# A change to a kernel

A Trainium2 kernel in raw Bass for eight cores. Each change is traced through the code before it is run; then its result is given, and at the end why.

## The inputs

From the reference program:

~~~python
kernel_name = 'mk_vit_tower_d1_tok_img1024_r4_29ede4'
~~~

The reference program's inputs, by name, type and shape, before any split over the cores:

~~~text
x: float32 [32, 3, 256, 256]
L0_tok_scharr: float32 [2, 1, 3, 3]
L0_attn_Wq: float32 [256, 1024]
L0_attn_Wk: float32 [256, 1024]
L0_attn_Wv: float32 [256, 1024]
L0_attn_W_pre_th: float32 [16, 16]
L0_attn_W_post_th: float32 [16, 16]
L0_attn_mem_k: float32 [16, 4, 64]
L0_attn_mem_v: float32 [16, 4, 64]
L0_attn_head_scale_params: float32 [1, 16, 1, 1]
L0_attn_Wg: float32 [256, 1024]
L0_attn_bg: float32 [1024]
L0_attn_Wo: float32 [1024, 256]
L0_ffn_w1: float32 [256, 1024]
L0_ffn_b1: float32 [1024]
L0_ffn_w2: float32 [1024, 256]
L0_ffn_b2: float32 [256]
~~~

## The kernel

This version passes the check below. Parts that the changes do not touch are left out, as marked.

~~~python
from contextlib import ExitStack
import concourse.bass as bass
from concourse import mybir
F32 = mybir.dt.float32
ALU = mybir.AluOpType
ACT = mybir.ActivationFunctionType
AXIS = mybir.AxisListType
P = 128
GRAY = (0.2989, 0.587, 0.114)
LN_EPS = 1e-5
NORM_EPS = 1e-12
QK_SCALE = 10.0
TOPK = 64
MASKED = -1e30
AHEAD = 2
WARM_UP = 10
TAKEN = -3e38
FIRST_SCHEDULE = {
    0: (("cur", "softmax"), ("first", "first_k", 1, 0), ("first", "first_sum_q", 1), ("first", "first_k", 1, 1),
        ("first", "first_turn_q", 1)),
    1: (("cur", "softmax"), ("first", "first_sum_k", 1), ("first", "dots1", 0, 4), ("first", "first_turn_k", 1),
        ("first", "dots1", 4, 6)),
    2: (("cur", "softmax"), ("first", "dots1", 6, 16)),
    3: (("cur", "softmax"), ("first", "weights", 0), ("first", "first_k_rows", 1)),
    4: (("cur", "softmax"), ("next", "load_x"), ("cur", "v", 0, 1)),
    5: (("cur", "softmax"), ("cur", "keep_h"), ("cur", "gate", 0, 1), ("cur", "v", 1, 3)),
    6: (("next", "gray"), ("cur", "softmax")),
    7: (("cur", "gate", 1, 2), ("cur", "softmax"), ("cur", "v", 3, 5), ("cur", "gate", 2, 3),
        ("next", "edges", 0, 1), ("cur", "gate", 3, 4)),
    8: (("cur", "softmax"), ("next", "edges", 1, 2), ("next", "moments"), ("next", "norm1"), ("next", "xn_t")),
    9: (("cur", "softmax"), ("next", "q", 0, 2)),
    10: (("cur", "softmax"), ("next", "q", 2, 4), ("next", "k", 0, 1)),
    11: (("next", "sum_q"), ("cur", "softmax"), ("next", "k", 1, 2), ("next", "turn_q"), ("next", "k", 2, 4),
        ("next", "root_q", 1, 2), ("next", "root_q", 0, 1), ("next", "sum_k")),
    12: (("next", "turn_k"), ("next", "root_k", 0, 2), ("cur", "softmax"), ("next", "dots1", 0, 12), ("next", "k_rows"),
        ("next", "dots1", 12, 16)),
    13: (("next", "dots0", 0, 2), ("cur", "softmax"), ("next", "dots0", 2, 4), ("first", "scale_wo", 0),
        ("next", "dots0", 4, 8)),
    14: (("cur", "softmax"),),
    15: (("cur", "softmax"),),
}
SCHEDULE = {
    0: (("prev", "values", 0, 3), ("cur", "softmax"), ("prev", "values", 3, 4), ("prev", "gate_heads", 0, 3),
        ("prev", "move_h"), ("prev", "gate_heads", 3, 4), ("next", "load_x"), ("cur", "v", 0, 1), ("next", "gray")),
    1: (("cur", "v", 1, 4), ("cur", "softmax"), ("cur", "keep_h")),
    2: (("cur", "softmax"), ("cur", "v", 4, 5), ("next", "edges", 0, 1)),
    3: (("cur", "softmax"), ("next", "edges", 1, 2)),
    4: (("cur", "gate", 0, 1), ("cur", "softmax"), ("next", "moments"), ("cur", "gate", 1, 2), ("next", "norm1"),
        ("cur", "gate", 2, 4), ("next", "xn_t")),
    5: (("cur", "softmax"),),
    6: (("prev", "project"), ("cur", "softmax")),
    7: (("cur", "softmax"), ("next", "q", 0, 1)),
    8: (("prev", "add_project"), ("next", "q", 1, 3), ("cur", "softmax"), ("prev", "norm2"), ("next", "q", 3, 4)),
    9: (("cur", "softmax"), ("next", "k", 0, 1), ("next", "sum_q")),
    10: (("next", "turn_q"), ("next", "root_q", 1, 2), ("next", "root_q", 0, 1), ("cur", "softmax"), ("next", "k", 1, 4)),
    11: (("cur", "softmax"), ("next", "sum_k"), ("prev", "xn2_t"), ("next", "turn_k"), ("next", "root_k", 0, 1)),
    12: (("cur", "softmax"), ("prev", "add_b2"), ("prev", "ffn_up", 0, 1), ("next", "dots1", 0, 8),
        ("next", "root_k", 1, 2), ("next", "dots1", 8, 16)),
    13: (("cur", "softmax"), ("next", "k_rows"), ("next", "dots0", 0, 4), ("prev", "ffn_up", 1, 2),
        ("next", "dots0", 4, 8)),
    14: (("cur", "softmax"), ("prev", "ffn_up", 2, 4)),
    15: (("prev", "ffn_down", 0, 2), ("cur", "softmax"), ("prev", "add_output")),
}
LAST_SCHEDULE = {
    0: (("prev", "values", 0, 1), ("prev", "gate_heads", 0, 1), ("prev", "values", 1, 2),
        ("prev", "gate_heads", 1, 2), ("cur", "softmax"), ("prev", "values", 2, 4), ("cur", "v", 0, 1)),
    1: (("prev", "gate_heads", 2, 3), ("cur", "softmax")),
    2: (("cur", "softmax"), ("prev", "move_h"), ("prev", "gate_heads", 3, 4)),
    3: (("cur", "keep_h"), ("cur", "gate", 0, 1), ("cur", "softmax")),
    4: (("cur", "softmax"), ("cur", "gate", 1, 2), ("cur", "v", 1, 2), ("cur", "gate", 2, 3), ("cur", "v", 2, 4)),
    5: (("cur", "softmax"),),
    6: (("cur", "softmax"), ("prev", "project")),
    7: (("prev", "add_project"), ("cur", "softmax")),
    8: (("cur", "v", 4, 5), ("cur", "softmax")),
    9: (("cur", "softmax"),),
    10: (("cur", "softmax"), ("prev", "norm2")),
    11: (("cur", "gate", 3, 4), ("own", "own_values", 0), ("prev", "xn2_t"), ("prev", "add_b2"), ("cur", "softmax")),
    12: (("cur", "softmax"), ("own", "own_project", 0)),
    13: (("own", "own_norm", 0), ("cur", "softmax"), ("prev", "ffn_up", 0, 4), ("prev", "ffn_down", 0, 1)),
    14: (("cur", "softmax"), ("prev", "ffn_down", 1, 2), ("own", "own_xn_t", 0), ("prev", "add_output"),
        ("own", "own_b2", 0)),
    15: (("own", "own_up", 0), ("own", "own_down", 0), ("cur", "softmax")),
}
OWN_STEPS = ("own_values", "own_project", "own_norm", "own_xn_t", "own_b2", "own_up", "own_down")
FIRST_STEPS = (("first_edges", 0), ("first_moments", 0), ("first_norm", 0), ("first_edges", 1), ("first_xn_t", 0),
               ("first_moments", 1), ("first_q", 0, 0), ("first_q", 0, 1), ("first_norm", 1), ("first_k", 0, 0),
               ("first_sum_q", 0), ("first_k", 0, 1), ("mem_k", 0), ("first_turn_q", 0), ("first_xn_t", 1),
               ("first_sum_k", 0), ("first_q", 1, 0), ("first_turn_k", 0), ("dots0", 0, 8), ("first_k_rows", 0),
               ("first_q", 1, 1))
class Tally:
    def __init__(self, eng):
        self.eng, self.seen = eng, {}
    def __call__(self, sem, events=1):
        self.seen[sem.name] = (sem, self.seen.get(sem.name, (sem, 0))[1] + events)
        return self.seen[sem.name][1]
    def peek(self, sem, events=1):
        return self.seen.get(sem.name, (sem, 0))[1] + events
def vit_layer(nc, x, scharr, Wq, Wk, Wv, W_pre, W_post, mem_k, mem_v, head_scale, Wg, bg, Wo, w1, b1, w2, b2, out):
    B, C, N, D = x.shape
    H, MEM, DH = mem_k.shape
    HD = H * DH
    KT = D // P
    TT = N // P
    FT = HD // P
    WF = w1.shape[1] // P
    J = MEM + N
    R = P // H
    NB = N // R
    NP = NB // 2
    J0 = MEM + P
    I1 = P - R
    REST = J - 2 * P
    assert H * R == P and TT == 2 and KT == 2 and 2 * DH == P and WF == FT == 8 and 0 < REST <= R
    def cols(b):
        return MEM + R * (b + 1)
    ORDER = [p for n in range(NP // 2) for p in (NP - 1 - n, n)]
    LAST_ORDER = ORDER[:5] + [6, 4, 7, 2, 5, 3, 9, 11, 8, 10, 12]
    assert NP == 16 and sorted(LAST_ORDER) == sorted(ORDER)
    FIRST_ORDER = [2, 6, 4, 3, 0, 5, 1, 15, 13, 14, 11, 12, 9, 10, 8, 7]
    assert sorted(FIRST_ORDER) == sorted(ORDER) and FIRST_ORDER[-1] == ORDER[-1] and LAST_ORDER[:AHEAD + 2] == ORDER[:AHEAD + 2]
    def later(s, n, order):
        return ((s + n) % NP, order if s + n < NP else ORDER)
    def before(s, order):
        return (s - 1, order) if s else (NP - 1, ORDER)
    def new_tile(s, order):
        return all((p < NP // 2) != (order[s] < NP // 2) for p in order[:s])
    def score_parts(p):
        n = cols(2 * p + 1)
        return [(0, (0, 1), n)] if 2 * n <= 512 else [(0, (0,), n - R), (n - R, (1,), n)]
    def negated(p):
        return any(plan(2 * p + k)[0] == "low" for k in range(2))
    def plan(b):
        n = cols(b)
        if n <= TOPK:
            return "all", 0, 0
        drop = n - TOPK
        low = drop // 8 + 1
        return ("low", low, drop % 8) if low < 8 else ("top", TOPK // 8, 7)
    with ExitStack() as ctx:
        def sb(name, shape):
            return ctx.enter_context(nc.sbuf_tensor(name, shape, F32))
        def sem(name):
            return ctx.enter_context(nc.semaphore(name))
# ... lines 144 to 166 left out
        xn_t = sb("xn_t", [P, KT, J])
        xn2_t = sb("xn2_t", [P, KT, N])
        out_sb = xn2_t
        q_t = sb("q_t", [P, FT, N])
        k_t = sb("k_t", [P, FT, J])
        v_sb = sb("v_sb", [P, 2, HD])
        gate_t = sb("gate_t", [P, FT, N])
        wide = sb("wide", [P, FT, N])
        dots0 = sb("dots0", [P, H, J0])
        dots1 = sb("dots1", [P, H, J])
        by_row = sb("by_row", [P, 2, 2, J])
        scores = sb("scores", [P, 4, 2, J])
# ... lines 179 to 187 left out
        shift = sb("shift", [P, 2, TT])
        root_q = sb("root_q", [P, TT, H])
        root_k = sb("root_k", [P, TT, H])
        k_rows = sb("k_rows", [P, N])
        top8 = sb("top8", [P, 2, 2, 8])
        cut8 = sb("cut8", [P, 2, 2, 8])
# ... lines 194 to 203 left out
        sum_rows = {"q": x_in[:, 1, 0], "k": x_in[:, 1, 1]}
        mix_in = dots1[:, 7, 0:2 * H].rearrange("p (n h) -> p n h", h=H)
        head_scale_in = xn2_t[:, 0, 0:FT]
        head_scale_all = xn2_t[:, 0, H:2 * H]
        bias_in = dots1[0:2 * FT, 4, 0:P]
        gray_w = dots1[:, 8, 0:1]
        roots = {"q": root_q, "k": root_k}
        v_rest = edge_hi[0:REST, :]
        pt_rest = edge_lo[0:REST].rearrange("p a b c -> p (a b c)")[:, 0:H * R].rearrange("p (h r) -> p h r", h=H)
        banks = [ctx.enter_context(nc.psum_tensor(f"bank{i}", [P, 512], F32)) for i in range(4)]
        score_ps = [ctx.enter_context(nc.psum_tensor(f"score_ps{i}", [P, 512], F32)) for i in range(2)]
        pt_ps = [ctx.enter_context(nc.psum_tensor(f"pt_ps{i}", [P, 512], F32)) for i in range(2)]
# ... lines 216 to 272 left out
        out_stored = sem("out_stored")
        by_row_here = [sem(f"by_row_here{i}") for i in range(2)]
        by_row_scaled = [sem(f"by_row_scaled{i}") for i in range(2)]
        by_row_free = [sem(f"by_row_free{i}") for i in range(2)]
# ... lines 277 to 287 left out
        ONE_BANK = ("project", "xn_t", "xn2_t", "sum_q", "sum_k", "turn_q", "turn_k", "k_rows", "own_project", "own_xn_t", "own_down")
        TWO_BANKS = ("first_edges", "own_values", "own_up")
        CHUNKS = ("values", "v", "gate", "edges", "q", "k", "dots1", "dots0", "ffn_up")
        HALF_BANK = ("first_q", "first_k")
        TILE_BANK = ("mem_k", "first_xn_t", "first_sum_q", "first_sum_k", "first_turn_q", "first_turn_k", "first_k_rows")
        def units(whose, step, *part):
            if step in ONE_BANK or step == "ffn_down" and part[0] == 0:
                return [step]
            if step in TWO_BANKS:
                return [f"{step}.{n}" if whose == "own" else f"{step}.{part[0]}.{n}" for n in range(2)]
            if step in TILE_BANK:
                return [f"{step}.{part[0]}"]
            if step in HALF_BANK:
                return [f"{step}.{part[0]}.{part[1]}"]
            return [f"{'first_' if whose == 'first' else ''}{step}.{n}" for n in range(*part)] if step in CHUNKS else []
        def rotate(steps, among=(0, 1, 2, 3)):
            names = [u for step in steps for u in units(*step)]
            return {u: among[n % len(among)] for n, u in enumerate(names)}
        def slots(schedule):
            return [step for s in range(NP) for step in schedule[s]]
        FILL = [("first", *step) for step in FIRST_STEPS]
        TAIL = [("own", step, 1) for step in OWN_STEPS]
        BANK = {}
        def bank(u):
            return banks[BANK[u]]
        def run(prologue, background, core, after=None):
            def steps(todo, i):
                for whose, step, *part in todo:
                    background(step, None if whose == "first" else i, *part)
            def batch(first, last, i):
                order, schedule = (FIRST_ORDER, FIRST_SCHEDULE) if first else (LAST_ORDER, LAST_SCHEDULE) if last else (ORDER, SCHEDULE)
                BANK.update(rotate(slots(schedule)))
                for s in range(NP):
                    core(s, order, first, last)
                    steps(schedule[s], i)
            BANK.update(rotate(FILL))
            prologue()
            steps(FILL, None)
            core(None, FIRST_ORDER, True, False)
            batch(True, False, 0)
            for i in range(1, B - 1):
# ... lines 329 to 333 left out
        def hurried(step, t):
            return step == "first_norm" or step == "own_norm" and t == TT - 1
        def load_halo(eng, image):
            for dx in range(3):
                lo, hi = max(0, 1 - dx), min(D, D + 1 - dx)
                eng.dma_start(halo[dx:dx + 3 * C - 2:3, :, lo:hi], image[:, P - 1:P + 1, lo + dx - 1:hi + dx - 1]
                              ).then_inc(halo_here, 16)
        @block.sync
        def _(sp):
            tally = Tally(sp)
            def prologue():
                for r in range(2):
                    sp.sem_inc(by_row_free[r], 1)
                with nc.allow_non_contiguous_dma(reason="weights of a few hundred words, once"):
                    sp.dma_start(dots1[:, 3, 0:18],
                                   scharr.rearrange("a b c d -> (a b c d)").partition_broadcast(P)).then_inc(loaded_filters, 16)
                    sp.wait_ge(zeroed, tally(zeroed))
# ... lines 351 to 372 left out
            def regroup(s, order):
                r = s % 2
                p = order[s]
                if new_tile(s, order):
                    sp.wait_ge(dots_ready, tally(dots_ready))
                sp.wait_ge(by_row_free[r], tally(by_row_free[r]))
                n = cols(2 * p + 1)
                for k in range(2):
                    b = 2 * p + k
                    src = dots0 if b < NB // 2 else dots1
                    i0 = R * (b % (NB // 2))
                    sp.dma_start(by_row[:, r, k, 0:n], src[i0:i0 + R, :, 0:n]).then_inc(by_row_here[r], 16)
            def background(step, i, lo=0, hi=1):
                if step == "load_x":
                    sp.wait_ge(halo_free, tally(halo_free))
                    load_halo(sp, x[i + 1])
                if step == "own_down":
                    sp.wait_ge(out_ready, tally(out_ready))
                    sp.dma_start(out[i, P * lo:P * lo + P], h_new[:, lo]).then_inc(out_stored, 16)
                if step == "add_output":
                    sp.wait_ge(out_ready, tally(out_ready))
                    sp.dma_start(out[i - 1].rearrange("(t p) d -> p t d", p=P), out_sb[:]).then_inc(out_stored, 16)
            def core(s, order, first, last):
                if s is None:
                    for n in range(AHEAD + 2):
                        regroup(n, order)
                elif s + AHEAD + 2 < NP or not last:
                    regroup(*later(s, AHEAD + 2, order))
            run(prologue, background, core)
        @block.gpsimd
        def _(pool):
            tally = Tally(pool)
            def chain(ins):
                ins.then_inc(pool_step, 1)
                pool.wait_ge(pool_step, tally(pool_step))
            def make_gray():
                pool.wait_ge(x_here, tally(x_here, 16))
                inner = gray[:, :, 1:D + 1]
                chain(pool.tensor_scalar(inner, x_in[:, 0], GRAY[0], 1.0, ALU.mult, ALU.mult))
                for c in (1, 2):
                    chain(pool.tensor_scalar(x_in[:, c], x_in[:, c], GRAY[c], 1.0, ALU.mult, ALU.mult))
                    chain(pool.tensor_tensor(inner, inner, x_in[:, c], ALU.add))
                pool.sem_inc(gray_ready, 1)
                pool.sem_inc(x_used, 1)
# ... lines 417 to 469 left out
            def normalise_prepare(w, t0=0, t1=TT):
                pool.wait_ge(mv_ready, tally(mv_ready, t1 - t0))
                rs, sh = rstd[:, w, t0:t1], shift[:, w, t0:t1]
                chain(pool.tensor_scalar(rs, mv[:, w, t0:t1, 1], LN_EPS, 1.0, ALU.add, ALU.mult))
                chain(pool.tensor_tensor(rs, rs, power[:].to_broadcast([P, t1 - t0]), ALU.pow))
                chain(pool.tensor_tensor(sh, mv[:, w, t0:t1, 0], rs, ALU.mult))
                chain(pool.tensor_scalar(sh, sh, -1.0, 1.0, ALU.mult, ALU.mult))
                pool.sem_inc(rstd_ready, 1)
            def inverse_root(norms):
                chain(pool.tensor_scalar(norms, norms, NORM_EPS * NORM_EPS, 1.0, ALU.max, ALU.mult))
                chain(pool.tensor_tensor(norms, norms, power[:].to_broadcast([P, H]), ALU.pow))
            def spread_root(t):
                inverse_root(root_k[:, t])
                chain(pool.tensor_scalar(k_spread[:, t].rearrange("p (r h) -> p r h", h=H),
                                         root_k[:, t].unsqueeze(1).to_broadcast([P, R, H]), 1.0, 1.0, ALU.mult, ALU.mult))
            def mask_future(s, order):
                pool.wait_ge(scores_copied, tally(scores_copied))
                for k in range(2):
                    n = cols(2 * order[s] + k)
                    own = scores[:, s % 4, k, n - R:n]
                    pool.tensor_tensor(own, own, future[:], ALU.subtract if negated(order[s]) else ALU.add).then_inc(scores_ready, 1)
            def scale_rows(s, order):
                r = s % 2
                n = cols(2 * order[s] + 1)
                if s == 0 or order is FIRST_ORDER and new_tile(s, order):
                    pool.wait_ge(k_rows_ready, tally(k_rows_ready))
                pool.wait_ge(by_row_here[r], tally(by_row_here[r], 32))
                keys = by_row[:, r, :, MEM:n]
                ins = pool.tensor_tensor(keys, keys, k_rows[:, 0:n - MEM].unsqueeze(1).to_broadcast([P, 2, n - MEM]), ALU.mult)
# ... lines 499 to 504 left out
            def core(s, order, first, last):
                if s is None:
                    scale_rows(0, order)
                    for n in range(AHEAD):
                        scale_rows(n + 1, order)
                        mask_future(n, order)
                    return
                if s + AHEAD < NP or not last:
                    mask_future(*later(s, AHEAD, order))
                if s + AHEAD + 1 < NP or not last:
                    scale_rows(*later(s, AHEAD + 1, order))
# ... lines 516 to 576 left out
        def _(pe):
            tally = Tally(pe)
            holder = {}
            def take_bank(u):
                holder[BANK[u]] = u
                pe.wait_ge(bank_free[BANK[u]], tally(bank_free[BANK[u]]))
                return bank(u)
            def copied(u):
                if holder[BANK[u]] == u:
                    pe.wait_ge(bank_free[BANK[u]], tally.peek(bank_free[BANK[u]]))
            def prologue():
                for k in range(2):
                    pe.sem_inc(score_free[k], 1)
                    pe.sem_inc(pt_free[k], 1)
                for i in range(4):
                    pe.sem_inc(bank_free[i], 1)
                pe.wait_ge(warm_ready, tally(warm_ready))
                for n in range(WARM_UP):
                    pe.matmul(score_ps[0][:, 0:D], warm[:, 0:P], warm, start=True, stop=True)
            def constants():
                pe.wait_ge(const_pe, tally(const_pe))
                ps = take_bank("mem_k.0")
                pe.transpose(ps[:, H * MEM:H * MEM + 2 * FT], bias_in, ident[0:2 * FT, 0:2 * FT])
                pe.transpose(ps[:, 0:H * MEM], dots0[0:H * MEM, 0, 0:P], ident[0:H * MEM, 0:H * MEM]
                             ).then_inc(pe_act[BANK["mem_k.0"]], 1)
            def score_products(s, order):
                r = s % 2
                p = order[s]
                pe.wait_ge(by_row_scaled[r], tally(by_row_scaled[r]))
                pe.wait_ge(score_free[r], tally(score_free[r]))
                for at, ks, n in score_parts(p):
                    mm = pe.matmul(score_ps[r][:, at:at + len(ks) * n], pre_mix[:], by_row[:, r, ks[0]:ks[-1] + 1, 0:n],
                                   start=True, stop=True)
                mm.then_inc(score_full[r], 1)
            def post_products(s, order):
                for k in range(2):
                    b = 2 * order[s] + k
                    n = cols(b)
                    pe.wait_ge(mix_ready, tally(mix_ready))
                    pe.wait_ge(pt_free[k], tally(pt_free[k]))
                    tiles = [(j, min(j + P, n)) for j in range(0, n, P)]
                    for t, (j0, j1) in enumerate(tiles):
                        last_mm = pe.matmul(pt_ps[k][0:j1 - j0, P * t:P * t + P], probs[:, s % 2, k, j0:j1], mix_n[:, s % 2, k, :],
                                            start=True, stop=True)
                    last_mm.then_inc(pt_full[k], 1)
            def core(s, order, first, last):
                if s is None:
                    for n in range(AHEAD):
                        score_products(n, order)
                    return
                if not (s == 0 and first):
                    post_products(*before(s, order))
                if s + AHEAD < NP or not last:
                    score_products(*later(s, AHEAD, order))
# ... lines 631 to 645 left out
            def project():
                for g in range(FT // 2):
                    copied(f"values.{g}")
                ps = take_bank("project")
                for t in range(TT):
                    for f in range(FT):
                        mm = pe.matmul(ps[:, D * t:D * t + D], heads_t[:, f, P * t:P * t + P], wo_sb[:, f, :],
                                       start=(f == 0), stop=(f == FT - 1))
                mm.then_inc(pe_dve[BANK["project"]], 1)
            def features(name, w, src, lo, hi):
                for u in range(lo, hi):
                    ps = take_bank(f"{name}.{u}")
                    for e in range(2):
                        f = 2 * u + e
                        for c in range(KT):
                            mm = pe.matmul(ps[:, N * e:N * e + N], w[:, c, P * f:P * f + P], src[:, c],
                                           start=(c == 0), stop=(c == KT - 1))
                    mm.then_inc(pe_act[BANK[f"{name}.{u}"]], 1)
            def sums_of_squares(u, of, t0, t1):
                ps = take_bank(u)
                toks = slice(P * t0, P * t1)
                for half in range(2):
                    sel = head_sel[:, 2 - 2 * half:34 - 2 * half]
                    for g in range(4):
                        mm = pe.matmul(ps[32 * g:32 * g + 32, toks], sel, squares[of][:, 4 * half + g, toks],
                                       start=(half == 0), stop=(half == 1))
                mm.then_inc(pe_act[BANK[u]], 1)
            def turn_sums(u, of, t0, t1):
                pe.wait_ge(sum_rows_ready, tally(sum_rows_ready))
                ps = take_bank(u)
                for t in range(t0, t1):
                    mm = pe.transpose(ps[:, P * t:P * t + P], sum_rows[of][:, P * t:P * t + P], ident[:])
                mm.then_inc(pe_act[BANK[u]], 1)
            def transposes(u, dst_act):
                ps = take_bank(u)
                for c in range(KT):
                    for t in range(TT):
                        mm = pe.transpose(ps[:, N * c + P * t:N * c + P * t + P], xn[:, t, P * c:P * c + P], ident[:])
                mm.then_inc(dst_act[BANK[u]], 1)
            def dots(name, t, heads, n):
                ps = take_bank(name)
                for at, h in enumerate(heads):
                    rows = slice(DH * (h % 2), DH * (h % 2) + DH)
                    mm = pe.matmul(ps[:, n * at:n * at + n], q_t[rows, h // 2, P * t:P * t + P], k_t[rows, h // 2, 0:n],
                                   start=True, stop=True)
                mm.then_inc(pe_act[BANK[name]], 1)
# ... lines 692 to 710 left out
            def own_product(u, src, w, t, before_it):
                ps = take_bank(u)
                for f in range(FT):
                    if f % (FT // 2) == 0:
                        copied(f"{before_it}.{2 * f // FT}")
                    mm = pe.matmul(ps[:, 0:D], src[:, f, P * t:P * t + P], w[:, f, :], start=(f == 0), stop=(f == FT - 1))
                mm.then_inc(pe_dve[BANK[u]], 1)
            def background(step, i, lo=0, hi=1):
# ... lines 719 to 722 left out
                if step in ("own_xn_t", "first_xn_t"):
                    here = xn_ready if step == "own_xn_t" and lo == 0 else xn_tile
                    pe.wait_ge(here, tally(here))
                    u = f"{step}.{lo}" if step == "first_xn_t" else step
# ... lines 727 to 741 left out
                if step == "own_down":
                    own_product(step, q_t, w2_sb, lo, "own_up")
                if step == "dots1":
                    for h in range(lo, hi):
                        copied(f"first_k.1.{h // 8}" if i is None else f"k.{h // 4}")
                        dots(f"first_dots1.{h}" if i is None else f"dots1.{h}", 1, [h], J)
                if step == "values":
                    values(lo, hi)
# ... lines 750 to 766 left out
                if step == "gate":
                    features("gate", wg_sb, xn_t[:, :, MEM:J], lo, hi)
                if step == "xn2_t":
                    pe.wait_ge(xn_ready, tally(xn_ready, 2))
                    transposes("xn2_t", pe_act)
                if step == "edges":
                    if lo == 0:
                        pe.wait_ge(gray_ready, tally(gray_ready))
                        pe.wait_ge(halo_here, tally(halo_here, 16 * 3))
                    for k in range(lo, hi):
# ... lines 777 to 782 left out
                        mm.then_inc(pe_act[BANK[f"edges.{k}"]], 1)
                if step == "ffn_up":
                    if lo == 0:
                        copied("xn2_t")
                    features("ffn_up", w1_sb, xn2_t, lo, hi)
                if step == "xn_t":
                    pe.wait_ge(xn_ready, tally(xn_ready, 2))
                    transposes("xn_t", pe_act)
                if step == "ffn_down":
                    if lo == 0:
                        for u in range(WF // 2):
                            copied(f"ffn_up.{u}")
                        take_bank("ffn_down")
                    ps = bank("ffn_down")
# ... lines 797 to 806 left out
                if step == "k":
                    features("k", wk_sb, xn_t[:, :, MEM:J], lo, hi)
                if step in ("sum_q", "sum_k"):
                    for n in range(FT // 2):
                        copied(f"{step[-1]}.{n}")
                    sums_of_squares(step, step[-1], 0, TT)
                if step in ("turn_q", "turn_k"):
                    turn_sums(step, step[-1], 0, TT)
                if step == "mem_k":
# ... lines 816 to 818 left out
                if step == "first_edges":
                    pe.wait_ge(gray_ready, tally(gray_ready))
                    for k in range(2):
# ... lines 822 to 825 left out
                        for dx in range(3):
                            pe.matmul(ps[:, 0:D], bands[:, k, dx, :], gray[:, lo, dx:dx + D], start=(dx == 0), stop=False)
                        if lo == 0 and k == 0:
                            pe.wait_ge(halo_w_ready, tally(halo_w_ready))
                            pe.wait_ge(halo_here, tally(halo_here, 16 * 3))
# ... lines 831 to 850 left out
                if step == "first_k_rows":
                    pe.wait_ge(k_root_ready, tally(k_root_ready))
                    u = f"{step}.{lo}"
                    pe.transpose(take_bank(u)[:, 0:P], k_spread[:, lo, :], ident[:]).then_inc(pe_act[BANK[u]], 1)
                if step == "k_rows":
                    pe.wait_ge(k_root_ready, tally(k_root_ready))
                    ps = take_bank(step)
                    for t in range(TT):
                        mm = pe.transpose(ps[:, P * t:P * t + P], k_spread[:, t, :], ident[:])
                    mm.then_inc(pe_act[BANK[step]], 1)
                if step == "dots0":
                    for u in range(lo, hi):
                        copied(f"first_k.0.{u // 4}" if i is None else f"k.{u // 2}")
                        h = 4 * (u // 2) + u % 2
                        dots(f"first_dots0.{u}" if i is None else f"dots0.{u}", 0, [h, h + 2], J0)
            run(prologue, background, core, lambda: post_products(NP - 1, LAST_ORDER))
        @block.scalar
        def _(act):
            tally = Tally(act)
            at = {}
            def full(u):
                act.wait_ge(pe_act[BANK[u]], tally(pe_act[BANK[u]]))
                return bank(u)
            def both(ins, u, ready):
                ins.then_inc(act_step, 1)
                act.wait_ge(act_step, tally(act_step))
                act.sem_inc(bank_free[BANK[u]], 1)
                act.sem_inc(ready, 1)
            def free(ins, u):
                ins.then_inc(bank_free[BANK[u]], 1)
            def halves(ps):
                return ps[:].rearrange("p (e n) -> p e n", e=2)
            def prologue():
                act.sem_inc(scores_free, 4)
                act.sem_inc(out_stored, 16)
                for t in range(TT):
                    act.dma_start(x_in[:, :, t], x[0, :, P * t:P * t + P].rearrange("c p d -> p c d")).then_inc(first_x_here[t], 16)
                act.dma_start(wq_sb[:], Wq.rearrange("(k p) n -> p k n", p=P)).then_inc(loaded_wq, 16)
                act.dma_start(wk_sb[:], Wk.rearrange("(k p) n -> p k n", p=P)).then_inc(loaded_wk, 16)
                act.wait_ge(table_ready, tally(table_ready))
                act.activation(table_warm[:], table_warm[:], ACT.Exp)
            def constants():
                act.wait_ge(const_act, tally(const_act))
                ps = full("mem_k.0")
                act.mul(half_bg[:], ps[:, H * MEM:H * MEM + FT], 0.5)
                act.copy(b1_sb[:], ps[:, H * MEM + FT:H * MEM + 2 * FT])
                for e in range(2):
                    rows = slice(DH * e, DH * e + DH)
                    src = ps[rows, 0:H * MEM].rearrange("p (f e m) -> p f e m", e=2, m=MEM)[:, :, e, :]
                    ins = act.copy(k_t[rows, :, 0:MEM], src)
                free(ins, "mem_k.0")
# ... lines 902 to 914 left out
            def exponentials(s, order):
                act.wait_ge(max_ready, tally(max_ready, 2))
                if plan(2 * order[s])[0] == "top":
                    act.mul(neg_max[:, s % 2, :], top8[:, s % 2, :, 0], -1.0).then_inc(act_step, 1)
                    act.wait_ge(act_step, tally(act_step))
                for k in range(2):
                    b = 2 * order[s] + k
                    n = cols(b)
                    kind = plan(b)[0]
                    act.activation(probs[:, s % 2, k, 0:n], scores[:, s % 4, k, 0:n], ACT.Exp,
                                   bias=neg_max[:, s % 2, k:k + 1], scale=-1.0 if negated(order[s]) else 1.0,
                                   accum_out=total[:, s % 2, k:k + 1] if kind == "all" else None).then_inc(exp_ready, 1)
            def normalise_mix(s, order):
                act.wait_ge(inv_ready, tally(inv_ready))
                for k in range(2):
                    act.mul(mix_n[:, s % 2, k, :], post_mix[:], inv_total[:, s % 2, k:k + 1]).then_inc(mix_ready, 1)
            def copy_probs(s, order):
                for k in range(2):
                    b = 2 * order[s] + k
                    n = cols(b)
                    act.wait_ge(pt_full[k], tally(pt_full[k]))
                    for t, j0 in enumerate(range(0, n, P)):
                        m = min(P, n - j0)
                        src = pt_ps[k][0:m, P * t:P * t + P].rearrange("p (r h) -> p h r", h=H)
                        dst = (pt0[0:m, :, R * b:R * b + R], pt1[0:m, :, R * b - I1:R * b - I1 + R] if b >= NB // 2 - 1 else None,
                               pt_rest)[t]
                        ins = act.copy(dst, src)
                    ins.then_inc(pt_free[k], 1)
            def core(s, order, first, last):
                if s is None:
                    for n in range(AHEAD):
                        copy_scores(n, order)
                    exponentials(0, order)
                    return
                if not (s == 0 and first):
                    copy_probs(*before(s, order))
                if s + AHEAD < NP or not last:
                    copy_scores(*later(s, AHEAD, order))
                at["slot"], at["order"], at["more"] = s, order, s + 1 < NP or not last
            def normalise(w, src):
                act.wait_ge(rstd_ready, tally(rstd_ready))
                for t in range(TT):
                    act.activation(xn[:, t], src[:, t], ACT.Identity, bias=shift[:, w, t:t + 1], scale=rstd[:, w, t:t + 1]
                                   ).then_inc(xn_ready, 1)
            def background(step, i, lo=0, hi=1):
                if step == "own_norm" and lo == 0:
                    act.wait_ge(rstd_ready, tally(rstd_ready))
                    act.activation(xn[:, lo], h_new[:, lo], ACT.Identity, bias=shift[:, 0, lo:lo + 1], scale=rstd[:, 0, lo:lo + 1]
# ... lines 963 to 968 left out
                        ins = act.activation(dst[:, lo], full(u)[:, 0:D], ACT.Abs, scale=0.5)
                        both(ins, u, first_abs) if k == 1 else free(ins, u)
                    if lo == TT - 1:
                        act.sem_inc(halo_free, 1)
                if step == "first_xn_t":
                    u = f"{step}.{lo}"
                    free(act.copy(xn_t[:, :, MEM + P * lo:MEM + P * lo + P], full(u)[:, 0:KT * P].rearrange("p (c n) -> p c n", c=KT)), u)
                if step in ("first_q", "first_k"):
                    toks = slice(P * lo, P * lo + P)
                    fs = slice(FT // 2 * hi, FT // 2 * (hi + 1))
                    dst = q_t if step == "first_q" else k_t[:, :, MEM:J]
                    u = f"{step}.{lo}.{hi}"
                    ps = full(u)[:].rearrange("p (f n) -> p f n", n=P)
                    act.copy(dst[:, fs, toks], ps)
                    free(act.activation(squares[step[-1]][:, fs, toks], ps, ACT.Square), u)
                if step in ("first_sum_q", "first_sum_k"):
                    u = f"{step}.{lo}"
                    toks = slice(P * lo, P * lo + P)
                    both(act.copy(sum_rows[step[-1]][:, toks], full(u)[:, toks]), u, sum_rows_ready)
                if step in ("first_turn_q", "first_turn_k"):
                    u = f"{step}.{lo}"
                    src = full(u)[:, P * lo:P * lo + P].rearrange("p (g m) -> p g m", g=4)[:, :, 0:4]
                    both(act.copy(roots[step[-1]][:, lo].rearrange("p (a g e) -> p g a e", a=2, g=4),
                                  src.rearrange("p g (a e) -> p g a e", a=2)), u, sums_ready)
                if step == "first_k_rows":
                    u = f"{step}.{lo}"
                    both(act.copy(k_rows[:, P * lo:P * lo + P], full(u)[:, 0:P]), u, k_rows_ready)
                if step == "own_xn_t":
                    ps = full(step)
                    both(act.copy(xn_t[:, :, P * lo:P * lo + P], ps[:, 0:KT * P].rearrange("p (c n) -> p c n", c=KT)), step, xn2_done)
                if step == "own_up":
                    u = "own_up.0"
                    ps = full(u)
                    for f in range(WF // 2):
                        ins = act.activation(q_t[:, f, P * lo:P * lo + P], ps[:, P * f:P * f + P], ACT.Relu, bias=b1_sb[:, f:f + 1])
                    free(ins, u)
                if step == "load_x":
                    act.wait_ge(x_used, tally(x_used))
                    act.dma_start(x_in[:], x[i + 1].rearrange("c (t p) d -> p c t d", p=P)).then_inc(x_here, 16)
                if step == "softmax":
                    normalise_mix(at["slot"], at["order"])
                    if at["more"]:
                        exponentials(*later(at["slot"], 1, at["order"]))
                if step in ("dots1", "dots0") and lo == 0:
                    act.wait_ge(q_root_ready, tally(q_root_ready))
                if step == "dots1":
                    for h in range(lo, hi):
                        u = f"first_dots1.{h}" if i is None else f"dots1.{h}"
                        ps = full(u)
                        ins = act.mul(dots1[:, h, :], ps[:, 0:J], root_q[:, 1, h:h + 1])
                        both(ins, u, dots_ready) if h == H - 1 else free(ins, u)
                if step == "dots0":
                    for n in range(lo, hi):
                        u = f"first_dots0.{n}" if i is None else f"dots0.{n}"
                        ps = full(u)
                        h = 4 * (n // 2) + n % 2
                        for e in range(2):
                            ins = act.mul(dots0[:, h + 2 * e, :], ps[:, J0 * e:J0 * e + J0], root_q[:, 0, h + 2 * e:h + 2 * e + 1])
                        both(ins, u, dots_ready) if n == 7 else free(ins, u)
                if step == "k_rows":
                    ps = full(step)
                    act.wait_ge(k_rows_free, tally(k_rows_free))
                    both(act.copy(k_rows[:], ps[:, 0:N]), step, k_rows_ready)
                if step == "v":
                    for n in range(lo, hi):
                        u = f"v.{n}"
                        ps = full(u)
                        jt, half = divmod(n, 2)
                        if n == 4:
                            for g in range(4):
                                ins = act.copy(v_rest[:, HD // 4 * g:HD // 4 * (g + 1)], ps[32 * g:32 * g + REST, 0:HD // 4])
                            free(ins, u)
                            continue
                        ins = act.copy(v_sb[:, jt, 512 * half:512 * half + 512], ps[:])
                        if n != 1:
                            free(ins, u)
                            continue
                        ins.then_inc(act_step, 1)
                        act.wait_ge(act_step, tally(act_step))
                        act.sem_inc(bank_free[BANK[u]], 1)
                        act.dma_start(v_sb[0:MEM, 0, :].rearrange("m (h d) -> m h d", h=H),
                                      mem_v.rearrange("h m d -> m h d")).then_inc(mem_v_here, 16)
                if step == "gate":
                    for n in range(lo, hi):
                        u = f"gate.{n}"
                        ps = full(u)
                        for e in range(2):
                            f = 2 * n + e
                            ins = act.activation(gate_t[:, f, :], ps[:, N * e:N * e + N], ACT.Tanh,
                                                 bias=half_bg[:, f:f + 1], scale=0.5)
                        both(ins, u, gates_ready) if n == FT // 2 - 1 else free(ins, u)
                if step == "norm2":
                    normalise(1, h_mid)
                if step == "xn2_t":
                    u = "xn2_t"
                    ps = full(u)
                    act.wait_ge(out_stored, tally(out_stored, 16))
                    both(act.copy(xn2_t[:], halves(ps)), u, xn2_done)
                if step == "edges":
                    if lo == 0:
# ... lines 1069 to 1074 left out
                    if hi == 2:
                        act.sem_inc(halo_free, 1)
                if step == "ffn_up":
                    for n in range(lo, hi):
                        u = f"ffn_up.{n}"
                        ps = full(u)
                        for e in range(2):
# ... lines 1082 to 1088 left out
                if step in ("q", "k"):
                    dst = q_t if step == "q" else k_t[:, :, MEM:J]
                    for n in range(lo, hi):
# ... lines 1092 to 1094 left out
                        free(act.activation(squares[step][:, 2 * n:2 * n + 2], halves(ps), ACT.Square), u)
                if step in ("sum_q", "sum_k"):
                    ps = full(step)
                    both(act.copy(sum_rows[step[-1]], ps[:, 0:N]), step, sum_rows_ready)
                if step in ("turn_q", "turn_k"):
                    ps = full(step)
                    for t in range(TT):
# ... lines 1102 to 1104 left out
                    both(ins, step, sums_ready)
            run(prologue, background, core, lambda: copy_probs(NP - 1, LAST_ORDER))
            act.wait_ge(out_stored, tally(out_stored, 16 * (1 + TT)))
        @block.vector
        def _(dve):
            tally = Tally(dve)
            def full(u):
                dve.wait_ge(pe_dve[BANK[u]], tally(pe_dve[BANK[u]]))
                return bank(u)
            def make_first_gray(t):
                dve.wait_ge(first_x_here[t], tally(first_x_here[t], 16))
                inner = gray[:, t, 1:D + 1]
                dve.tensor_scalar(inner, x_in[:, 0, t], GRAY[0], None, ALU.mult).then_inc(dve_step, 1)
                for c in (1, 2):
                    dve.wait_ge(dve_step, tally(dve_step))
                    dve.scalar_tensor_tensor(out=inner, in0=x_in[:, c, t], scalar=GRAY[c], in1=inner, op0=ALU.mult, op1=ALU.add
                                             ).then_inc(dve_step, 1)
                dve.wait_ge(dve_step, tally(dve_step))
                dve.sem_inc(gray_ready, 1)
            def prologue():
                dve.wait_ge(loaded_filters, tally(loaded_filters, 16))
                dve.wait_ge(taps_ready, tally(taps_ready))
                for k in range(2):
                    for dy in range(3):
                        for dx in range(3):
                            tap = dots1[:, 3, 9 * k + 3 * dy + dx:9 * k + 3 * dy + dx + 1]
                            band = bands[:, k, dx, :]
                            if dy == 0:
                                ins = dve.tensor_scalar(band, dots1[:, dy, 0:P], tap, None, ALU.mult)
                            else:
                                ins = dve.scalar_tensor_tensor(out=band, in0=dots1[:, dy, 0:P], scalar=tap, in1=band,
                                                               op0=ALU.mult, op1=ALU.add)
                            ins.then_inc(dve_step, 1)
# ... lines 1138 to 1148 left out
            def memory_norms():
                dve.wait_ge(const_dve, tally(const_dve))
                mem = slice(0, H * MEM)
                dve.scalar_tensor_tensor(out=dots0[mem, 1, 0:DH], in0=dots1[mem, 5, 0:DH], scalar=1.0,
                                         in1=dots1[mem, 5, 0:DH], op0=ALU.mult, op1=ALU.mult,
                                         accum_out=total[mem, 0, 0:1]).then_inc(mv_ready, 1)
            def views(s, order):
                p = order[s]
                return ([plan(2 * p + k) for k in range(2)],
                        [scores[:, s % 4, k, 0:cols(2 * p + k)] for k in range(2)],
                        [work[:, k, 0:cols(2 * p + k)] for k in range(2)])
            def find_max(s, order):
                plans, src, _ = views(s, order)
                dve.wait_ge(scores_ready, tally(scores_ready, 2))
                for k in range(2):
                    if plans[k][0] == "top":
                        dve.max(top8[:, s % 2, k, :], src[k]).then_inc(max_step[k], 1)
                    elif negated(order[s]):
                        dve.tensor_reduce(neg_max[:, s % 2, k:k + 1], src[k], AXIS.X, ALU.min).then_inc(max_ready, 1)
                    else:
                        dve.tensor_reduce(neg_max[:, s % 2, k:k + 1], src[k], AXIS.X, ALU.max, negate=True).then_inc(max_ready, 1)
            def give_max(s, order):
                for k, (kind, _, _) in enumerate(views(s, order)[0]):
                    if kind == "top":
                        dve.wait_ge(max_step[k], tally(max_step[k]))
                        dve.sem_inc(max_ready, 1)
            def start_cut(s, order):
                plans, src, wrk = views(s, order)
                for k in range(2):
                    if plans[k][0] == "low":
                        dve.max(cut8[:, s % 2, k, :], src[k]).then_inc(block_step[k], 1)
                    elif plans[k][0] == "top":
                        dve.match_replace(wrk[k], top8[:, s % 2, k, :], src[k], TAKEN).then_inc(block_step[k], 1)
            def find_cut(s, order):
                plans, src, wrk = views(s, order)
                for r in range(1, 8):
                    for k in range(2):
                        if r < plans[k][1] and not (r == 1 and plans[k][0] == "top"):
                            dve.wait_ge(block_step[k], tally(block_step[k]))
                            dve.match_replace(wrk[k], cut8[:, s % 2, k, :], src[k] if r == 1 else wrk[k], TAKEN
                                              ).then_inc(block_step[k], 1)
                    for k in range(2):
                        if r < plans[k][1]:
                            dve.wait_ge(block_step[k], tally(block_step[k]))
                            dve.max(cut8[:, s % 2, k, :], wrk[k]).then_inc(block_step[k], 1)
# ... lines 1194 to 1206 left out
            def give_inverse(s, order):
                summed = [k for k in range(2) if plan(2 * order[s] + k)[0] != "all"]
                if summed:
                    dve.wait_ge(sum_step, tally(sum_step, len(summed)))
                dve.reciprocal(inv_total[:, s % 2, :], total[:, s % 2, :]).then_inc(inv_ready, 1)
                dve.sem_inc(scores_free, 1)
            def core(s, order, first, last):
                new = (0, order) if s is None else later(s, 1, order)
                more = s is None or s + 1 < NP or not last
                if more:
                    find_max(*new)
                if s is not None:
                    cut_and_sum(s, order)
                if more:
                    give_max(*new)
                    start_cut(*new)
                if s is not None:
                    give_inverse(s, order)
                if more:
                    find_cut(*new)
            def moments(w, src):
                for t in range(TT):
                    dve.bn_stats(stats[:, t, :], src[:, t]).then_inc(dve_step, 1)
                for t in range(TT):
                    dve.wait_ge(dve_step, tally(dve_step))
                    dve.bn_aggr(mv[:, w, t, :], stats[:, t, :]).then_inc(mv_ready, 1)
            def gate_heads(lo, hi):
                for g in range(lo, hi):
                    u = f"values.{g}"
                    ps = full(u)
                    fs = slice(2 * g, 2 * g + 2)
                    if g == 0:
                        dve.wait_ge(gates_ready, tally(gates_ready))
                    dve.scalar_tensor_tensor(out=heads_t[:, fs, :], in0=gate_t[:, fs, :], scalar=1.0,
                                             in1=ps[:].rearrange("p (f n) -> p f n", n=N), op0=ALU.add, op1=ALU.mult
                                             ).then_inc(bank_free[BANK[u]], 1)
            def background(step, i, lo=0, hi=1):
# ... lines 1244 to 1248 left out
                if step == "own_values":
                    for n in range(2):
                        u = f"own_values.{n}"
                        ps = full(u)
                        fs = slice(FT // 2 * n, FT // 2 * (n + 1))
                        if lo == 0 and n == 0:
                            dve.wait_ge(gates_ready, tally(gates_ready))
                        dve.scalar_tensor_tensor(out=heads_t[:, fs, own], in0=gate_t[:, fs, own], scalar=1.0,
# ... lines 1257 to 1314 left out
CORES = 8
_INS = ["x", "L0_tok_scharr", "L0_attn_Wq", "L0_attn_Wk", "L0_attn_Wv", "L0_attn_W_pre_th", "L0_attn_W_post_th", "L0_attn_mem_k",
        "L0_attn_mem_v", "L0_attn_head_scale_params", "L0_attn_Wg", "L0_attn_bg", "L0_attn_Wo", "L0_ffn_w1", "L0_ffn_b1",
        "L0_ffn_w2", "L0_ffn_b2"]
def kernel(**inputs):
# ... lines 1320 to 1328 left out
    for name in _INS:
        a = _np.asarray(inputs[name])
        if name in ("L0_attn_W_pre_th", "L0_attn_W_post_th"):
            a = _np.tile(a.T, (P // a.shape[0], 1))
# ... lines 1333 to 1335 left out
        args.append(nc.dram_tensor(f"in_{name}_dram", shape, _mybir.dt.from_np(a.dtype), kind="ExternalInput").ap())
    out = nc.dram_tensor("out_dram", (share, rows, width), _mybir.dt.float32, kind="ExternalOutput").ap()
# ... lines 1338 to 1343 left out
~~~

## The check

Each version is built for the chip and then run in the instruction-level simulator with its race detector on. The run must end, and the outputs must be finite and agree with the reference within bounds. A version can fail by a data race, a semaphore race, a deadlock, NaN or inf, wrong values, a read of memory that it has not written, or a refusal by the build. The simulator fills memory that was never written with NaN and refuses most reads of bytes that still belong to an earlier tile. The race detector takes semaphore waits and drains, with what follows from them, as order. Queue order serves between TensorE's matmuls and transposes, except in the row-tile case below; on another engine it does not order a compute instruction's write after an earlier compute instruction's read, whatever the distance. It also counts as data races, when nothing orders them, two engines on one PSUM bank and 32-partition quadrant, reads included; two matmuls from different row tiles of one tiling mode into one bank and quadrant; and two Pool instructions in which different Q7 cores both read or both write the same 16 partitions, the cores being counted from each operand's start partition. A wait on an engine's compute instruction covers its earlier compute instructions. Most reads of SBUF or PSUM bytes last written under another tensor's name are refused, padding included.

## Change 1, to the kernel above

~~~diff
--- before.py
+++ after.py
@@ -52,13 +52,14 @@
     7: (("cur", "softmax"), ("next", "q", 0, 1)),
     8: (("prev", "add_project"), ("next", "q", 1, 3), ("cur", "softmax"), ("prev", "norm2"), ("next", "q", 3, 4)),
     9: (("cur", "softmax"), ("next", "k", 0, 1), ("next", "sum_q")),
-    10: (("next", "turn_q"), ("next", "root_q", 1, 2), ("next", "root_q", 0, 1), ("cur", "softmax"), ("next", "k", 1, 4)),
-    11: (("cur", "softmax"), ("next", "sum_k"), ("prev", "xn2_t"), ("next", "turn_k"), ("next", "root_k", 0, 1)),
-    12: (("cur", "softmax"), ("prev", "add_b2"), ("prev", "ffn_up", 0, 1), ("next", "dots1", 0, 8),
-        ("next", "root_k", 1, 2), ("next", "dots1", 8, 16)),
-    13: (("cur", "softmax"), ("next", "k_rows"), ("next", "dots0", 0, 4), ("prev", "ffn_up", 1, 2),
-        ("next", "dots0", 4, 8)),
-    14: (("cur", "softmax"), ("prev", "ffn_up", 2, 4)),
+    10: (("next", "turn_q"), ("next", "root_q", 1, 2), ("next", "root_q", 0, 1), ("cur", "softmax"), ("next", "k", 1, 3)),
+    11: (("cur", "softmax"), ("next", "dots1", 0, 4), ("next", "k", 3, 4), ("prev", "xn2_t"), ("next", "dots1", 4, 8),
+        ("next", "sum_k")),
+    12: (("prev", "add_b2"), ("cur", "softmax"), ("next", "turn_k"), ("next", "root_k", 0, 1), ("prev", "ffn_up", 0, 1),
+        ("next", "dots1", 8, 12), ("next", "root_k", 1, 2), ("prev", "ffn_up", 1, 2), ("next", "dots1", 12, 16)),
+    13: (("cur", "softmax"), ("next", "dots0", 0, 2), ("next", "k_rows"), ("prev", "ffn_up", 2, 3),
+        ("next", "dots0", 2, 6), ("prev", "ffn_up", 3, 4), ("next", "dots0", 6, 8)),
+    14: (("cur", "softmax"),),
     15: (("prev", "ffn_down", 0, 2), ("cur", "softmax"), ("prev", "add_output")),
 }
 LAST_SCHEDULE = {
@@ -1011,6 +1012,8 @@
                         exponentials(*later(at["slot"], 1, at["order"]))
                 if step in ("dots1", "dots0") and lo == 0:
                     act.wait_ge(q_root_ready, tally(q_root_ready))
+                if step == "dots1" and lo == 0 and i is not None:
+                    act.wait_ge(by_row_here[0], 16 * NP * (i + 1))
                 if step == "dots1":
                     for h in range(lo, hi):
                         u = f"first_dots1.{h}" if i is None else f"dots1.{h}"
~~~

### Trace

1. The diff, hunk by hunk.
   - `SCHEDULE[10]`: `k` now ends at unit 2.
   - `SCHEDULE[11]`: adds `dots1` 0..4, `k.3` and `dots1` 4..8. `sum_k` moves to the end of the slot. `turn_k` and `root_k 0,1` leave.
   - `SCHEDULE[12]`: `add_b2` goes before softmax. `turn_k` and `root_k 0,1` arrive, `dots1` 8..16 is cut in two, and `ffn_up.1` arrives.
   - `SCHEDULE[13]` and `[14]`: `dots0` is cut 0..2, 2..6, 6..8, `k_rows` follows the first piece, and `ffn_up` 2 and 3 come forward from slot 14.
   - Scalar background: one new wait on `by_row_here[0]` at the head of a non-first `dots1`.

2. Units and banks. `k` still covers 0..4, `dots1` 0..16, `dots0` 0..8 and `ffn_up` 0..4, each once. `rotate` assigns banks from the new order, and all engines walk the same schedule. PE takes a bank after `bank_free`, and the consumer frees it in the same order, so unit n waits only for the previous user of its bank. Only names and positions change.

3. Does `dots1.0` at slot 11 read finished q and k? Head h uses `k_t[rows, h // 2]`. Unit `k.u` fills f = 2u and 2u+1, which are heads 4u..4u+3. `copied(f"k.{h // 4}")` asks for k.0 for heads 0..3 and k.1 for heads 4..7, both issued by slot 10. For heads 8..15 it asks for k.2 and k.3, and k.3 is issued in slot 11 before them. If the bank was taken again, `take_bank` has already waited for its release. That release is on the Square, and a wait on it covers the earlier copy into `k_t`. All q units were covered by `copied` in `sum_q` at slot 9. ACT writes `k_t[:, 6:8]` for k.3 while the neighbouring dots read f = 0..3, so those bytes are disjoint.

4. Is `root_q` ready? `dots1` with lo == 0 waits on `q_root_ready`. Pool does `root_q 1,2` then `root_q 0,1` at slot 10, fed by ACT's `turn_q` in slot 10. The `dots1` wait still precedes the `dots0` wait, so the first event (t = 1) goes to `dots1`, which reads `root_q[:, 1]`. The pairing stands, as far as the Pool code is printed.

5. Does the early write of `dots1` overtake SP's regroup reads? In ORDER = 15,0,14,1,...,9,6,8,7, even slots have p >= 8 and read `dots1`; odd slots read `dots0`. The last `dots1` reader is slot 14 (p = 8), r = 0. Before the change, ACT's `core(12)` had run `copy_scores` for slot 14 before writing; at slot 11 it has only reached slot 13. The new wait must therefore carry this order.

6. The value waited for. Each regroup issues two DMAs of +16 each, so 32 per slot. Eight even slots give 256 per batch, and `16 * NP * (i + 1)` = 256(i+1). For i = 0 that is 256, for i = 1 it is 512, and at the last, i = B-2, it is 256(B-1). The initial `regroup` of slots 0..3 belongs to batch 0, and each later batch gets its slots 0..3 from the previous batch's slots 12..15. The printed Pool wait is cumulative too. The Trainium skill's DMA page says that only the full increment means all data has landed. Here the total includes both DMAs of slot 14, so every `dots1` read has ended.

7. Can a later increment meet that wait early? The next increment on `by_row_here[0]` comes from slot 0 of the next batch. `new_tile(0, ORDER)` is true, so SP first waits for `dots_ready`, which ACT raises after head 15, behind this wait. Earlier same-parity regroups are chained by `by_row_free`. A value of 256(i+1) is reached only by slot 14, so no semaphore race follows.

8. Batch 0 uses FIRST_ORDER, with `dots1` readers in slots 7..14. Slot 14 is even and covered by the wait; slot 13 is odd. ACT reaches `dots1` in slot 12, after the `copy_scores` calls for slots 13 and 14, so the added wait is already implied there.

9. Can the wait hang? SP issues the slot 14 regroup in `core(10)`, after `by_row_free[0]` for slot 12. PE's products for slot 12 are in its `core(10)`, Pool scaled them in its `core(9)`, and ACT's `copy_scores` for slot 12 is in its `core(10)`, ahead of ACT slot 11. The line that raises `by_row_free` is left out, but the printed use of slot 12 needs nothing from ACT after slot 10. SP's slot 15 `add_output` belongs to the previous batch by then. No printed edge forms a cycle.

10. The moved `sum_k`, `turn_k` and `root_k`. PE's `sum_k` waits for all four k copies, the last in slot 11. ACT raises `sum_rows_ready` at the end of slot 11. PE's `turn_k` in slot 12 takes it, then ACT raises `sums_ready`, which Pool's root work in slot 12 consumes. Pool's `core(12)` before that needs slot 14 scores copied (ACT `core(12)`) and slot 15 rows landed, neither depending on `root_k`. PE's `k_rows` in slot 13 needs `k_root_ready` from slot 12. Pool's `core(13)`, whose `scale_rows` for next slot 0 waits on `k_rows_ready`, comes after Pool has done both roots. ACT's slot 13 softmax needs slot 14 scores, masked in Pool `core(12)`. The order is acyclic.

11. `dots0` starts in slot 13 as before. Its last reader is slot 15, and ACT's `copy_scores` for slot 15 in `core(13)` implies that load. The lo == 0 wait fires once, and n == 7 still raises `dots_ready`.

12. `ffn_up` and `add_b2`. `ffn_up.0` still follows `copied("xn2_t")`, and `ffn_down` waits for all four units. The hidden destination and the `squares` buffers are left out. If they share bytes, `sum_k` and its ACT copy still precede `ffn_up.0`. `add_b2` remains after `xn2_t`, whose ACT part is in slot 11. Its body is left out, but no printed line makes it depend on softmax of slot 12.

13. Every operand is of an existing kind and no buffer is added. The riskiest access is ACT's write of `dots1` at slot 11 against slot 14's DMA read. `act.wait_ge(by_row_here[0], 16 * NP * (i + 1))` closes it exactly. The remaining risk lies in left-out lines; the forecast is a pass.

Verdict before the run: it passes the check (chance of passing: 85 in 100).

### Result

The version passed the check. It also gave the right result on a Trainium2 chip.

## Why change 1 passed

A near version failed with a data race:

~~~text
RaceCondition: Single-core race (core 0)
WRITE(dots1) without proper synchronization with prior op READ(dots1) that updates by_row_here0 to 496, but this WRITE only waited on by_row_here0 >= 480. The prior op is SDMA packets on HWDGE queue of SP (qSPDynamicHW) engines 0,1,2,3,4,5,6,7 (#87 on engine 0).
Prior Instruction I-180 :  SP DMACopy wait:S[by_row_free0]>=16 out=[dt.float32@by_row_set:[[1040, 128], [1, 1], [1, 148]]] in=[dt.float32@dots1_set:[[4160, 8], [260, 16], [1, 148]]] queue=qSPDynamicHW mode=Copy oob_is_err=True cce_op=AluOpType.bypass single_packet=False ant_dge_precooked=False  update:S[by_row_here0]+=16
[cut]
~~~

From that version to this one:

~~~diff
--- before.py
+++ after.py
@@ -1013,4 +1013,6 @@
                 if step in ("dots1", "dots0") and lo == 0:
                     act.wait_ge(q_root_ready, tally(q_root_ready))
+                if step == "dots1" and lo == 0 and i is not None:
+                    act.wait_ge(by_row_here[0], 16 * NP * (i + 1))
                 if step == "dots1":
                     for h in range(lo, hi):
~~~

The new order puts `("next", "dots1", 0, 4)` in slot 11, where ACT overwrites `dots1`. The last DMA that reads it is the regroup for slot 14 (p = 8). ACT's `core(11)` has only reached `copy_scores` for slot 13, so the order that `core(12)` used to give, through slot 14, is missing.

`act.wait_ge(by_row_here[0], 16 * NP * (i + 1))` supplies it. Eight even slots with two DMAs of 16 give 256 per batch, so the wait is 512 at i = 1, reached only when both slot 14 DMAs have landed.

The near version lacks exactly these two lines. Its write had waited for 480, which is 256 plus 7 × 32, the count after slot 12. The unordered read raises the count to 496, which makes it the first slot 14 DMA. Its 148 columns fit p = 8: 4 + 8 × 18.

The deciding rule comes from the message and the DMA skill page: a DMA's read is over for others once its full increment has been waited for, and the 480 waited for here does not reach it. The chip result covers the passing version; no chip result is shown for the near version.

The trace in hindsight. The forecast was right. Steps 5 and 6 decided it: slot 14 is the last `dots1` reader, and 256(i+1) includes both of its DMAs. The message confirms the counts, since 480 and 496 lie just below 512. 

Several closings rested on left-out lines: step 3 on the ACT copy into `k_t`, step 4 on Pool's root steps, step 9 on who raises `by_row_free`, and step 12 on the `ffn_up` destination and `add_b2`. The pass settles these for the run as checked. The message's `by_row_free0` wait of 16 also fits step 9: the sixteenth even regroup, with one initial increment and fifteen releases.

To carry over. When a change moves the overwrite of a shared buffer to an earlier slot, find the last DMA that still reads it. Then check that the writer waits for that DMA's full count, itself or through the waits of other engines, because an earlier wait that came with the old slot may no longer reach it.
